# A change to a kernel

A Trainium2 kernel in raw Bass. Each change is traced through the code before it is run; then its result is given, and at the end why.

## The inputs

From the reference program:

~~~python
kernel_name = 'mk_gnn_preln_d4_gnn_r8_d888a6'
~~~

The reference program's inputs, by name, type and shape:

~~~text
x: float32 [6250, 256]
src: int32 [106250]
dst: int32 [106250]
edge_attr_64: float32 [106250, 64]
edge_weight: float32 [106250]
L0_gnn_fw1: float32 [256, 64]
L0_gnn_fb1: float32 [256]
L0_gnn_fw2: float32 [256, 256]
L0_gnn_fb2: float32 [256]
L0_gnn_w1: float32 [256, 256]
L0_gnn_w2: float32 [256, 256]
L0_gnn_b2: float32 [256]
L0_gnn_w3: float32 [256, 256]
L0_gnn_b3: float32 [256]
L1_gnn_W0: float32 [256, 256]
L1_gnn_att_src0: float32 [1, 8, 32]
L1_gnn_att_dst0: float32 [1, 8, 32]
L1_gnn_b0: float32 [256]
L1_gnn_W1: float32 [64, 256]
L1_gnn_att_src1: float32 [1, 1, 64]
L1_gnn_att_dst1: float32 [1, 1, 64]
L1_gnn_b1: float32 [64]
L2_gnn_W: float32 [256, 256]
L2_gnn_b: float32 [256]
L3_gnn_W1: float32 [256, 64]
L3_gnn_b1: float32 [64]
L3_gnn_g1: float32 [64]
L3_gnn_be1: float32 [64]
L3_gnn_W2: float32 [64, 2]
L3_gnn_b2: float32 [2]
L3_gnn_g2: float32 [2]
L3_gnn_be2: float32 [2]
L3_gnn_Wd: float32 [2, 256]
L3_gnn_bd: float32 [256]
~~~

## The kernel

This version passes the check below. Parts that the changes do not touch are left out, as marked.

~~~python
from contextlib import ExitStack, contextmanager
import concourse.bass as bass
from concourse import mybir
F32 = mybir.dt.float32
I32 = mybir.dt.int32
U32 = mybir.dt.uint32
U8 = mybir.dt.uint8
ALU = mybir.AluOpType
ACT = mybir.ActivationFunctionType
AX = mybir.AxisListType
P = 128
N = 6250
E = 106250
D = 256
KH = D // P
PLANES = KH + 1
RING = 3
ROWS = 8
AHEAD = 4
TURN = 2 * RING
TILES = 832
GT = 4
GROUPS = TILES // GT
NB = 4
ITERS = GROUPS // NB
CT = 4
CN = CT * P
CHUNKS = 13
NT = CHUNKS * CT
NP = CHUNKS * CN
PEEL = 5
PAD_DST = 6300
NW = NP
# ... lines 34 to 36 left out
H3 = 64
OC = 2
# ... lines 39 to 45 left out
SEG = GT * NB
RUN = GT * P
LANES = P // OC
LONG = 144
PAIRS = GROUPS - P * LONG // RUN
QUADS = -(-PAIRS // LANES)
# ... lines 52 to 56 left out
INPUTS = {
# ... lines 58 to 63 left out
    "gat_w": ([D, D], F32), "gat_w_t": ([D, D], F32), "att_src": ([D], F32), "att_dst": ([D], F32),
    "gat_b": ([D], F32), "mean_w": ([D, D], F32), "mean_b": ([D], F32),
    "gcn_w1": ([D, H3], F32), "gcn_b1": ([H3], F32), "gcn_g1": ([H3], F32), "gcn_be1": ([H3], F32),
    "gcn_w2": ([H3, OC], F32), "gcn_b2": ([OC], F32), "gcn_g2": ([OC], F32), "gcn_be2": ([OC], F32),
    "gcn_wd": ([OC, D], F32), "gcn_bd": ([D], F32),
}
# ... lines 70 to 76 stand in the diff
    def __init__(self, eng, sem, base=0):
        self.eng, self.sem, self.base, self.n = eng, sem, base, 0
    def link(self, instruction):
        instruction.then_inc(self.sem, 1)
        self.n += 1
        self.eng.wait_ge(self.sem, self.base + self.n)
def hold(eng, ph, sem, value):
    eng.wait_ge(sem, value)
    eng.sem_inc(ph.seen, 1)
class Phase:
    def __init__(self, nc, tag):
        self.nc, self.tag, self.stack, self.sems, self.free = nc, tag, ExitStack(), [], []
        self.seen = self.sem("seen")
# ... lines 90 to 95 left out
    def sb(self, name, shape, dtype=F32):
        return self.stack.enter_context(self.nc.sbuf_tensor(f"{self.tag}_{name}", shape, dtype))
    def ps(self, name, cols, rows=P):
        return self.stack.enter_context(self.nc.psum_tensor(f"{self.tag}_{name}", [rows, cols], F32))
    def sem(self, name, free=0):
        s = self.nc.alloc_semaphore(f"{self.tag}_{name}")
        self.sems.append(s)
        if free:
            self.free.append((s, free))
        return s
# ... lines 106 to 112 left out
def on_all(ap, n, rows=P):
# ... lines 114 to 121 left out
def staggered(eng, step, lag, count=CHUNKS, peel=CHUNKS):
# ... lines 123 to 148 left out
class Norm:
    def __init__(self, ph, shared, ring=2):
        self.ph, self.nc, self.shared, self.ring = ph, ph.nc, shared, ring
# ... lines 152 to 184 left out
    def deviations(self, act, c):
        act.wait_ge(self.mv_done, c.n + 1)
        self.nc.scalar.activation(self.std[c.p][:, :], self.mv[c.p][:, :, 1], ACT.Ln,
                                  bias=self.shared["eps"][:, 0:1]).then_inc(self.log_done, 1)
# ... lines 189 to 196 left out
        for lo, hi in BANKS:
# ... lines 198 to 211 left out
    ps = ph.ps(name, 2 * CT * D)
    return [ps[:, p * CT * D:(p + 1) * CT * D] for p in range(2)]
def wait_stored(eng, ph, stored, c, each=16):
# ... lines 215 to 220 left out
    for lo, hi in BANKS:
        last = nc.scalar.activation(flat[:, lo:hi], psO[c.p][:, lo:hi], ACT.Copy)
# ... lines 223 to 265 left out
                nc.vector.tensor_copy(sh["iota"][:, :], iota_i[:, :])
                nc.vector.tensor_copy(sh["part"][:, :], part_i[:, :])
# ... lines 268 to 280 left out
        runs = [ph.sb(f"runs{i}", [P, TILES], I32) for i in range(3)]
# ... lines 282 to 285 left out
        runs_in, cut_done, cut_out = ph.sem("runs_in"), ph.sem("cut_done"), ph.sem("cut_out")
# ... lines 287 to 369 left out
        nc.gpsimd.tensor_copy(idx[q][:, :], sh["src_sb"][:, bass.ds(it * SEG, SEG)]).then_inc(idx_done, 1)
# ... lines 371 to 392 left out
    return nc.vector.tensor_tensor(sel, sh["iota"][:, :].unsqueeze(1).to_broadcast([P, GT, P]),
                                   col.unsqueeze(2).to_broadcast([P, GT, P]), ALU.is_equal)
# ... lines 395 to 399 left out
        self.eng, self.sh, self.lag, self.body = eng, sh, lag, None
        self.regs = [eng.alloc_register(f"{tag}_base{t}") for t in range(NB * GT)]
# ... lines 402 to 432 left out
        rows = [ph.sb(f"rows{i}", [P, GT, D]) for i in range(NB)]
        idx = [ph.sb(f"idx{i}", [P, SEG], I32) for i in range(2)]
        sel = [ph.sb(f"sel{i}", [P, GT, P]) for i in range(NB)]
# ... lines 436 to 441 left out
        psa = ph.ps("psa", 1024)
        S = ph.sem
# ... lines 444 to 456 left out
        win_done = S("win_done", 2 * NB)
        added = S("added", GT)
# ... lines 459 to 527 left out
                def select(it, b, t):
                    g = it * NB + b
                    if t == 0:
                        dve.wait_ge(win_done, 2 * g + 2)
                    ins = nc.vector.tensor_scalar(sel[b][:, t, :], sh["iota"][:, :], sh["rel"][:, bass.ds(g * GT + t, 1)],
                                                  cut[:, bass.ds(g * GT + t, 1)], ALU.is_equal, ALU.mult)
                    if t == GT - 1:
                        ins.then_inc(sel_done, 1)
# ... lines 536 to 550 left out
                def add(it, b, bases, t):
                    g = it * NB + b
                    if t % 2 == 0:
                        dve.wait_ge(win_done, 2 * g + t // 2 + 2 * NB + 1)
                    dve.wait_ge(added, GT * g + t + GT)
                    a = acc[:, :, bass.ds(bases[t], P)]
                    nc.vector.tensor_tensor(a, a, psa[:, t * D:(t + 1) * D].rearrange("p (k r) -> p k r", k=KH),
                                            ALU.add).then_inc(added, 1)
# ... lines 559 to 604 left out
                    last = nc.tensor.matmul(psw[:, 0:D], sh["ones"][:, :], fw2[:, k, :], start=(k == 0), stop=(k == KH - 1))
# ... lines 606 to 667 left out
        S = ph.sem
# ... lines 669 to 805 left out
                    last = nc.tensor.matmul(psO[0][:, 0:D], sh["ones"][:, :], w3[:, k, :], start=(k == 0), stop=(k == KH - 1))
# ... lines 807 to 848 left out
def edges_gat(nc, dram, sh, acc):
    W2 = 2 * HEADS
    WC = W2 + 1
    DW = D + HEADS
# ... lines 853 to 857 left out
        rows = [ph.sb(f"rows{i}", [P, SEG, DW]) for i in range(RING)]
        sel = [ph.sb(f"sel{i}", [P, SEG, P]) for i in range(2)]
# ... lines 860 to 882 left out
        psa = ph.ps("psa", GT * 512)
        ends_at, lanes_at, fall_at = 0, 2 * SEG, 4 * SEG
        spread_at = fall_at + 1
        S = ph.sem
        acc_zero = S("acc_zero")
# ... lines 888 to 906 left out
        win_done = S("win_done", RING * NB * GT)
        added = S("added", GT)
        spare = [s[0:HEADS, :, :].rearrange("h t e -> h (t e)") for s in sel]
        one = spare[1][:, 0:TILES]
        row = {"first": ph.sb("row_first", [HEADS, TILES], I32), "last": spare[1][:, TILES:2 * TILES].bitcast(I32),
               "prev": spare[0][:, 0:TILES].bitcast(I32), "next": spare[0][:, TILES:2 * TILES].bitcast(I32)}
# ... lines 913 to 976 left out
                def select(c, b):
                    act.wait_ge(off_done, c.n * NB + b + 1)
                    s = sel[c.p][:, b * GT:(b + 1) * GT, :].rearrange("p t e -> p (t e)")
                    nc.scalar.activation(s, s, ACT.Relu, scale=-1.0, bias=1.0).then_inc(sel_done, 1)
# ... lines 981 to 1028 left out
                nc.vector.tensor_reduce(head_of[:, :], sh["ident"][:, :].rearrange("p (t h) -> p h t", h=HEADS), AX.X, ALU.add)
# ... lines 1030 to 1037 left out
                nc.vector.tensor_scalar(minus[:, :], sh["part"][:, :], -1.0, None, ALU.mult)
                nc.vector.tensor_scalar(minus0[:, :], sh["ident"][:, 0:1], -1.0, None, ALU.mult).then_inc(setup, 1)
# ... lines 1040 to 1172 left out
                    nc.tensor.transpose(val_ps, src_v[c.p][:, :], sh["ident"][:, :]).then_inc(val_done, 1)
# ... lines 1174 to 1187 left out
                    nc.tensor.transpose(val_ps, both[:, :], sh["ident"][:, :]).then_inc(max_ps, 1)
# ... lines 1189 to 1193 left out
                    nc.tensor.matmul(out, lrelu[1 - c.p][:, 1, (SEG - 1) * HEADS:SH], sh["ident"][:, P - 1:P],
                                     start=True, stop=False)
# ... lines 1196 to 1257 left out
def nodes_gat(nc, dram, sh, acc):
    W2 = 2 * HEADS
    DEEP = 3
    with Phase(nc, "n2") as ph:
# ... lines 1262 to 1266 left out
        top, den = (pair_of(ph, n, [P, CT, HEADS]) for n in ("top", "den"))
# ... lines 1268 to 1270 left out
        ps = ph.ps("psU", DEEP * CT * D)
# ... lines 1272 to 1274 left out
        S = ph.sem
# ... lines 1276 to 1292 left out
        with nc.Block() as block:
# ... lines 1294 to 1372 left out
            def _(dve):
# ... lines 1374 to 1432 left out
                def table(n):
# ... lines 1434 to 1458 left out
            def _(pe):
                pe.wait_ge(w_in, 32)
                def sums(n):
# ... lines 1462 to 1485 left out
                    project(nc, psU[n % DEEP], hT[n % 2], w).then_inc(mm_done, 1)
                def step(new, mid, old):
                    if new is not None:
                        sums(new)
                    if old is not None:
# ... lines 1491 to 1535 stand in the diff
                    eng.wait_ge(win_done, ROWS + mine[i - 2] + 1)
                eng.wait_ge(src_in[h][i % 2], 16 * (i // 2 + 1))
                for j in range(0, P, 16):
                    eng.load(regs, src_r[0:1, h, i % 2, j:j + 16])
                    for k, reg in enumerate(regs):
# ... lines 1541 to 1566 stand in the diff
                    for t in range(asked[g]):
                        tile = g * GT + t
                        nc.gpsimd.indirect_dma_start(
# ... lines 1570 to 1578 stand in the diff
                    nc.vector.tensor_tensor(sel[g % ROWS][:, :, :], iota_ps.unsqueeze(1).to_broadcast([P, GT, P]),
                                            col.unsqueeze(2).to_broadcast([P, GT, P]), ALU.is_equal).then_inc(sel_done, 1)
                def add(g):
# ... lines 1582 to 1605 stand in the diff
                    ch.link(nc.vector.tensor_tensor(upper[:, :], upper[:, :], psa[:, NT:2 * NT], ALU.subtract))
                    ch.link(nc.vector.tensor_tensor(ends[:, :], upper[:, :], psa[:, 0:NT], ALU.add))
# ... lines 1608 to 1654 stand in the diff
    MIX = 8
    SPANS = [-(-(-(-N // P) - j) // MIX) for j in range(MIX)]
    WIDE = SPANS[0] * H3
    PERIODS = GROUPS // PERIOD
    looks = [g for g in range(2 * PERIOD, PERIODS * PERIOD) if g % PERIOD % 2 == 0]
    look_of = {g: n for n, g in enumerate(looks)}
    mine = [[g for g in range(21 + 2 * h, GROUPS, 4 * PERIOD)] for h in range(2)]
    turn_of = {g: (h, i) for h in range(2) for i, g in enumerate(mine[h])}
    asked = [GT - (g in look_of or g in turn_of) for g in range(GROUPS)]
    rows_due = lambda g: 16 * sum(asked[g % ROWS:g + 1:ROWS])
    slot_of = lambda g: g // PERIOD % SLOTS
    table = dram["tab3"]
# ... lines 1667 to 1676 stand in the diff
                                                           for n in ("src", "dst", "prev", "lo", "hi"))
        tabs = ph.sb("tabs", [P, NT, H3])
        mix_b = ph.sb("mix_b", [P, SLOTS, 3, P])
        hot = [ph.sb(f"hot{i}", [P, MIX, P]) for i in range(BUFS)]
        part = [ph.sb(f"part{i}", [P, SPANS[0], H3]) for i in range(2)]
        own = [[ph.sb(f"own{h}{q}", [P, H3]) for q in range(2)] for h in range(2)]
        src_r = ph.sb("src_r", [1, 2, 2, P], I32)
        psa = ph.ps("psa", DEEP * GT * P)
        consts = ph.ps("consts", 512)
# ... lines 1686 to 1692 stand in the diff
        iota_in, sel_done = S("iota_in"), S("sel_done")
        tabs_in = S("tabs_in")
        mix_in = [S(f"mix_in{i}") for i in range(SLOTS)]
        hot_done, found_done, part_done, look_done = S("hot_done"), S("found_done"), S("part_done"), S("look_done")
        src_in = [[S(f"src_in{h}{q}") for q in range(2)] for h in range(2)]
        row_in = [[S(f"row_in{h}{q}") for q in range(2)] for h in range(2)]
        win_done = S("win_done", ROWS)
        added = S("added", DEEP * GT)
        by_tile = lambda g: psa[:, g % DEEP * GT * P:(g % DEEP + 1) * GT * P].rearrange("p (t n) -> p t n", n=P)
        found_of = lambda n: found[:, n % 2 * 512:n % 2 * 512 + WIDE]
        def first_indices(eng, h):
            regs = [eng.alloc_register(f"l3_row{h}{i}") for i in range(16)]
            fetch_indices(eng, h, 0)
            return regs
        def fetch_indices(eng, h, i):
            at = (mine[h][i] * GT + GT - 1) * P
            eng.dma_start(src_r[:, h, i % 2, :], dram["src_flat"][:, at:at + P]).then_inc(src_in[h][i % 2], 16)
        def fetch_rows(eng, h, regs, i):
            if i + 1 < len(mine[h]):
                fetch_indices(eng, h, i + 1)
            if i >= 2:
                eng.wait_ge(win_done, ROWS + mine[h][i - 2] + 1)
            eng.wait_ge(src_in[h][i % 2], 16 * (i // 2 + 1))
            for j in range(0, P, 16):
                eng.load(regs, src_r[0:1, h, i % 2, j:j + 16])
                for k, reg in enumerate(regs):
                    row = eng.snap(reg, min_val=0, max_val=NP - 1)
                    eng.dma_start(own[h][i % 2][j + k:j + k + 1, :], table[bass.ds(row, 1), :]).then_inc(row_in[h][i % 2], 16)
        ph.begin()
        with nc.Block() as block_:
            @block_.sync
# ... lines 1724 to 1735 stand in the diff
                        if earlier:
                            sp.wait_ge(hot_done, earlier[-1] + 1)
                    at = (k * PERIOD * GT + GT - 1) * P
                    apart = 2 * GT * P
                    for t in range(3):
                        sp.dma_start(mix_b[:, k % SLOTS, t, :],
                                     dram["mix_row"][:, at + t * apart:at + t * apart + P].broadcast_to([P, P])
                                     ).then_inc(mix_in[k % SLOTS], 16)
                for k in range(2, 4):
                    mixes(k)
                sp.wait_ge(bytes_out, 32)
# ... lines 1747 to 1769 left out
                            sp.dma_start(tile[c:c + 1, PAIRS:PAIRS + P], flat[:, far:far + (P - 1) * LONG + 1:LONG]
                                         ).then_inc(dst_in, 16)
                for i in range(len(mine[0])):
                    for k in range(4 * i + 4, min(4 * i + 8, PERIODS)):
                        mixes(k)
                    fetch_rows(sp, 0, regs, i)
# ... lines 1776 to 1784 stand in the diff
                    pool.wait_ge(win_done, g + 1)
                    for t in range(asked[g]):
                        tile = g * GT + t
                        nc.gpsimd.indirect_dma_start(
                            out=rows[g % ROWS][:, t, :], out_offset=None, in_=table[:, :],
                            in_offset=bass.IndirectOffsetOnAxis(ap=sh["src_sb"][:, tile:tile + 1].bitcast(U32), axis=0),
                        ).then_inc(gathered[g % ROWS], 16)
            @block_.vector
            def _(dve):
                regs = [dve.alloc_register(f"l3_base{t}") for t in range(GT)]
                def select(g):
                    dve.wait_ge(win_done, g + 1)
                    col = sh["rel"][:, g * GT:(g + 1) * GT]
                    nc.vector.tensor_tensor(sel[g % ROWS][:, :, :], iota_ps.unsqueeze(1).to_broadcast([P, GT, P]),
                                            col.unsqueeze(2).to_broadcast([P, GT, P]), ALU.is_equal).then_inc(sel_done, 1)
                def add(g):
                    bases = window_bases(dve, regs, sh, g)
                    dve.wait_ge(win_done, g + ROWS + 1)
                    for t in range(GT):
                        dve.wait_ge(added, GT * (g + DEEP) + t)
                        a = acc[:, bass.ds(bases[t], P)]
                        nc.vector.tensor_tensor(a, a, by_tile(g)[0:H3, t, :], ALU.add).then_inc(added, 1)
                def one_hots(n):
                    g = looks[n]
                    dve.wait_ge(mix_in[slot_of(g)], 48 * ((g // PERIOD - slot_of(g)) // SLOTS + (slot_of(g) >= 2)))
                    if n >= BUFS:
                        dve.wait_ge(found_done, n - BUFS + 1)
                    row = mix_b[:, slot_of(g), g % PERIOD // 2, :]
                    nc.vector.tensor_tensor(hot[n % BUFS][:, :, :], row.unsqueeze(1).to_broadcast([P, MIX, P]),
                                            at_ps.unsqueeze(2).to_broadcast([P, MIX, P]), ALU.is_equal).then_inc(hot_done, 1)
                def choose(n):
                    g = looks[n]
                    tile = g * GT + GT - 1
                    dve.wait_ge(found_done, n + 1)
                    nc.vector.scalar_tensor_tensor(out=part[n % 2][:, :, :],
                                                   in0=sh["iota"][:, 0:SPANS[0]].unsqueeze(2).to_broadcast([P, SPANS[0], H3]),
                                                   scalar=block[:, tile:tile + 1],
                                                   in1=found_of(n).rearrange("p (h n) -> p h n", n=H3),
                                                   op0=ALU.is_equal, op1=ALU.mult).then_inc(part_done, 1)
                    dve.wait_ge(part_done, n + 1)
                    nc.vector.tensor_reduce(rows[g % ROWS][:, GT - 1, :], part[n % 2][:, :, :].rearrange("p h n -> p n h"),
# ... lines 1826 to 1849 stand in the diff
                    nc.vector.tensor_scalar(long_lo[:, :], long_src[:, :], P - 1, None, ALU.bitwise_and)
                    nc.vector.tensor_scalar(long_hi[:, :], long_src[:, :], 7, None, ALU.logical_shift_right).then_inc(long_done, 1)
                    dve.wait_ge(long_done, 1)
                    nc.vector.scalar_tensor_tensor(out=long_row[:, :], in0=long_lo[:, :], scalar=float(NT), in1=long_hi[:, :],
                                                   op0=ALU.mult, op1=ALU.add).then_inc(long_done, 1)
# ... lines 1855 to 1858 left out
                    nc.vector.tensor_tensor(cont[:, :], first_r[:, :], prev_r[:, :], ALU.is_equal).then_inc(linked, 1)
                    dve.wait_ge(linked, 1)
                    nc.vector.tensor_tensor(one[:, :], one[:, :], cont[:, :], ALU.mult).then_inc(linked, 1)
                    dve.wait_ge(linked, 2)
                nc.vector.tensor_copy(iota_ps, sh["iota"][:, :]).then_inc(iota_in, 1)
                nc.vector.scalar_tensor_tensor(out=at_ps, in0=sh["iota"][:, 0:MIX], scalar=float(P),
                                               in1=sh["part"][:, 0:1].to_broadcast([P, MIX]),
                                               op0=ALU.mult, op1=ALU.add).then_inc(iota_in, 1)
                dve.wait_ge(iota_in, 2)
# ... lines 1868 to 1881 left out
            def _(pe):
                def look_up(n):
                    pe.wait_ge(hot_done, n + 1)
                    if n >= 2:
                        pe.wait_ge(part_done, n - 1)
                    for j in range(MIX):
                        last = nc.tensor.matmul(found_of(n)[:, 0:SPANS[j] * H3].rearrange("p (h n) -> p h n", n=H3),
                                                hot[n % BUFS][:, j, :], tabs[:, j:j + (SPANS[j] - 1) * MIX + 1:MIX, :],
                                                start=(j == 0), stop=(j == MIX - 1))
                    last.then_inc(found_done, 1)
                pe.wait_ge(tabs_in, 16)
                for g in range(GROUPS):
# ... lines 1894 to 1904 left out
                    for t in range(GT):
                        left = own[h][i % 2] if g in turn_of and t == GT - 1 else rows[b][:, t, :]
                        last = nc.tensor.matmul(by_tile(g)[0:H3, t, :], left[:, 0:H3], sel[b][:, t, :], start=True, stop=True)
                    last.then_inc(win_done, 1)
def nodes_mean(nc, dram, sh, acc, acc3, inv, dinv_c):
    DEEP = 4
    with Phase(nc, "n3") as ph:
        w = ph.sb("w", [P, KH, H3])
        X = [ph.sb(f"X{r}", [P, CT, D]) for r in range(DEEP)]
# ... lines 1914 to 1917 left out
        ps = ph.ps("psU", DEEP * CT * D)
        psU = [ps[:, r * CT * D:(r + 1) * CT * D] for r in range(DEEP)]
        S = ph.sem
# ... lines 1921 to 2079 left out
def edges_pairs(nc, dram, sh, acc3, dinv_r, last_edge, has, dinv_c, keep, one, cont, keep_long, long_row):
    W = NT * OC
    SP_N = SEG * P
    BUFS = 4
# ... lines 2084 to 2088 left out
    with Phase(nc, "l4") as ph:
# ... lines 2090 to 2098 left out
        hot = [ph.sb(f"hot{i}", [P, RUN]) for i in range(NB)]
        owns = ph.sb("owns", [P, 2 * NB, RUN])
        own = [owns[:, i, :] for i in range(2 * NB)]
# ... lines 2102 to 2106 left out
        spread = ph.sb("spread", [P, QUADS, LANES])
# ... lines 2108 to 2112 left out
        X = ph.sb("X", [P, NT, D])
# ... lines 2114 to 2121 left out
        S = ph.sem
# ... lines 2123 to 2132 left out
        w3_in, scaled, counted, mv_done, log3_done, std3_done, shift_done, h_done = (S(n) for n in (
            "w3_in", "scaled", "counted", "mv_done", "log3_done", "std3_done", "shift_done", "h_done"))
# ... lines 2135 to 2139 left out
        with nc.Block() as block:
# ... lines 2141 to 2217 left out
                def one_hots(q, turn):
                    it = turn * BUFS + q
                    act.wait_ge(bytes_in[q], turn * 32 + 32)
                    for b in range(NB - 1):
                        act.wait_ge(hot_act, it * (NB - 1) + b + 1)
                        nc.scalar.activation(dif[b][:, :], lo_b[q][:, b * RUN:(b + 1) * RUN], ACT.Abs,
                                             bias=minus[:, 0:1]).then_inc(dif_done, 1)
                        if b:
                            one_hot(it, b - 1)
                    one_hot(it, NB - 2)
# ... lines 2228 to 2245 left out
            def _(dve):
                ch = Chain(dve, link)
                nc.vector.tensor_scalar(minus[:, :], sh["part"][:, :], -1.0, None, ALU.mult).then_inc(setup, 1)
# ... lines 2249 to 2252 left out
                    nc.vector.tensor_reduce(pick[0:W, at:at + 1], sh["ident"][0:W, 0:W].rearrange("p (h c) -> p c h", c=OC)
                                            [:, c:c + 1, :], AX.X, ALU.add)
# ... lines 2255 to 2282 left out
                    nc.vector.tensor_scalar(hot[b][:, :], lo_b[q][:, b * RUN:(b + 1) * RUN], sh["part"][:, 0:1], None,
                                            ALU.is_equal).then_inc(hot_dve, 1)
# ... lines 2285 to 2346 left out
                ch.link(nc.vector.tensor_scalar(valid[:, full:full + 1, :], sh["part"][:, 0:1].unsqueeze(2).to_broadcast([P, 1, OC]),
                                                float(N % P), None, ALU.is_lt))
# ... lines 2349 to 2376 left out
                for c in range(CHUNKS):
                    dve.wait_ge(mm_done, c + 1)
                    rows = X[:, c * CT:(c + 1) * CT, :]
# ... lines 2380 to 2382 left out
            def _(pe):
# ... lines 2384 to 2391 left out
                def look_up(it, b):
                    g = it * NB + b
                    if b < NB - 1:
                        pe.wait_ge(hot_act, (it + 1) * (NB - 1) + b + 1)
                    else:
                        pe.wait_ge(hot_dve, it + 1)
                    pe.wait_ge(masked, g + 1 + NB)
                    nc.tensor.matmul(psg[:, b * RUN:(b + 1) * RUN], tab[:, :], hot[b][:, :],
                                     start=True, stop=True).then_inc(looked, 1)
# ... lines 2401 to 2417 left out
                nc.tensor.matmul(psg[0:OC, PAIRS:PAIRS + P], scan_long[:, :, LONG - 1], sh["ident"][:, :],
                                 start=True, stop=True).then_inc(ends_ps, 1)
                nc.tensor.transpose(psg[0:OC, RUN:RUN + P], of_col[:, :], sh["ident"][:, :]).then_inc(ends_ps, 1)
# ... lines 2421 to 2438 left out
                nc.tensor.matmul(psg[:, 0:W], sh["ones"][:, :], node[:, :, :].rearrange("p t c -> p (t c)"),
                                 start=True, stop=True).then_inc(y_sum, 1)
                pe.wait_ge(dev_done, 1)
                nc.tensor.matmul(psg[:, RUN:RUN + W], sh["ones"][:, :], sq[:, :, :].rearrange("p t c -> p (t c)"),
                                 start=True, stop=True).then_inc(dev_sum, 1)
# ... lines 2444 to 2462 left out
def bass_gnn_stack(nc, dram):
    with ExitStack() as ctx:
        def keep(name, shape, dtype=F32):
# ... lines 2466 to 2470 left out
        with nc.sbuf_tensor("acc0", [P, KH, NW], F32) as acc:
# ... lines 2472 to 2474 left out
        with nc.sbuf_tensor("acc1", [P, PLANES, NW], F32) as acc:
            edges_gat(nc, dram, sh, acc)
            nodes_gat(nc, dram, sh, acc)
        with ExitStack() as last:
            def late(name, shape, dtype=F32):
                return last.enter_context(nc.sbuf_tensor(name, shape, dtype))
            last_edge = late("last_edge", [P, NT], I32)
            inv, has, dinv_c = late("inv", [P, NT]), late("has", [P, NT]), late("dinv_c", [P, NT])
# ... lines 2483 to 2494 stand in the diff
        out = np.full((rows, *a.shape[1:]), value, a.dtype)
        out[:a.shape[0]] = a
        return out
    def cols(a):
        return np.ascontiguousarray(a.reshape(TILES, P).T)
# ... lines 2500 to 2535 left out
~~~

## The check

Each version is built for the chip and then run in the instruction-level simulator with its race detector on. The run must end, and the outputs must be finite and agree with the reference within bounds. A version can fail by a data race, a semaphore race, a deadlock, NaN or inf, wrong values, a read of memory that it has not written, or a refusal by the build. The simulator fills memory that was never written with NaN and refuses most reads of bytes that still belong to an earlier tile.

## Change 1, to the kernel above

~~~diff
--- before.py
+++ after.py
@@ -70,7 +70,7 @@
 SCRATCH = {
     "tab0": [NP, D], "x1": [NP, D], "tab1": [NP, D + HEADS], "pen": [2, TILES, P], "pen_h": [TILES * HEADS, 2, P], "att_tab": [NW, 2 * HEADS],
     "x2": [NP, D], "tab2": [NP, D], "x3": [NP, D], "tab3": [NP, H3],
-    "tab4": [NP, OC], "deg_row": [1, NP], "sums": [TILES * P, OC], "mix_row": [1, TILES * P],
+    "tab4": [NP, OC], "deg_row": [1, NP], "sums": [TILES * P, OC], "mix_row": [1, TILES * P], "dinv_row": [1, NP],
 }
 SCRATCH_BYTES = {"lo_row": [1, TILES * P], "hi_row": [1, TILES * P], "rel_row": [1, TILES * P]}
 class Chain:
@@ -1491,45 +1491,59 @@
                         turn(old)
                         product(old)
                 unrolled(step)
-def edges_rows(nc, dram, sh, tag, table, width, acc, deep, degree):
-    blocks = [(0, P), (P, P)] if width == D else [(0, width)]
-    wide = len(blocks) * P
-    rows_n = min(width, P)
-    LAG = deep - 1
-    BY_ROW = 10
+def edges_mean(nc, dram, sh, acc, tabs, block, inv, last_edge, has, dinv_c):
+    BY_ROW, PERIOD, FIRST, SLOTS = 10, 7, 14, 4
+    MIX = 8
+    BANKS_A = 5
+    LAG = 2
+    HIGHS = [-(-(-(-N // P) - j) // MIX) for j in range(MIX)]
+    ROUNDS = [(0, 2), (2, 4), (4, 6), (6, HIGHS[0])]
     first_at, apart = 20, (GROUPS - 24) // BY_ROW
     by_row = {g: h for h in range(2) for g in range(first_at + h * (apart // 2), first_at + h * (apart // 2) + apart * BY_ROW, apart)}
     turn_of = {g: (h, (g - first_at - h * (apart // 2)) // apart) for g, h in by_row.items()}
-    asked = [GT - (g in by_row) for g in range(GROUPS)]
+    looks = [g + (g in by_row) for g in range(FIRST, GROUPS - 2, PERIOD)]
+    look_of = {g: n for n, g in enumerate(looks)}
+    asked = [GT - (g in by_row or g in look_of) for g in range(GROUPS)]
     rows_due = lambda g: 16 * sum(asked[g % ROWS:g + 1:ROWS])
-    with Phase(nc, tag) as ph:
-        rows = [ph.sb(f"rows{i}", [P, GT, width]) for i in range(ROWS)]
+    round_at = {g - 6 + r: (n, r) for n, g in enumerate(looks) for r in range(len(ROUNDS))}
+    table = dram["tab2"]
+    with Phase(nc, "l2") as ph:
+        rows = [ph.sb(f"rows{i}", [P, GT, D]) for i in range(ROWS)]
         sel = [ph.sb(f"sel{i}", [P, GT, P]) for i in range(ROWS)]
-        dinv_r, inv, last_edge, has, dinv_c = degree
-        deg_c = ph.sb("deg_c", [P, NT])
+        runs, mixed, mix_f = ph.sb("runs", [P, TILES], I32), ph.sb("mixed", [P, TILES], I32), ph.sb("mix_f", [P, TILES])
+        mix_b = ph.sb("mix_b", [P, SLOTS, P])
+        hot = [ph.sb(f"hot{i}", [P, MIX, P]) for i in range(2)]
+        mask = [ph.sb(f"mask{i}", [P, HIGHS[0]]) for i in range(2)]
+        deg_c, deg_l = ph.sb("deg_c", [P, NT]), ph.sb("deg_l", [P, NT])
         upto, upper, ends = ph.sb("upto", [P, P]), ph.sb("upper", [P, NT]), ph.sb("ends", [P, NT])
-        deg_in, acc_zero, cols_done, cols_in = ph.sem("deg_in"), ph.sem("acc_zero"), ph.sem("cols_done"), ph.sem("cols_in")
-        counted, ranked, rooted, spread, roots = (ph.sem(n) for n in ("counted", "ranked", "rooted", "spread", "roots"))
-        psa = ph.ps("psa", deep * GT * wide)
-        iota_ps = ph.ps("iota_ps", 512)[:, 0:P]
+        own = [[ph.sb(f"own{h}{q}", [P, D]) for q in range(2)] for h in range(2)]
+        src_r = ph.sb("src_r", [1, 2, 2, P], I32)
+        psa = ph.ps("psa", BANKS_A * 512)
+        found = ph.ps("found", 1024)
+        consts = ph.ps("consts", 512)
+        iota_ps, at_ps = consts[:, 0:P], consts[:, P:P + MIX]
         S = ph.sem
+        deg_in, cols_done, cols_in, acc_zero = S("deg_in"), S("cols_done"), S("cols_in"), S("acc_zero")
+        counted, ranked, rooted, roots, roots_out = (S(n) for n in ("counted", "ranked", "rooted", "roots", "roots_out"))
+        runs_in, mix_done, mix_out, tabs_in = S("runs_in"), S("mix_done"), S("mix_out"), S("tabs_in")
+        mix_in = [S(f"mix_in{i}") for i in range(SLOTS)]
+        hot_done, found_done, chosen = S("hot_done"), S("found_done"), S("chosen")
         gathered = [S(f"gathered{i}") for i in range(ROWS)]
         iota_in, sel_done = S("iota_in"), S("sel_done")
-        own = [[ph.sb(f"own{h}{q}", [P, width]) for q in range(2)] for h in range(2)]
-        src_r = ph.sb("src_r", [1, 2, 2, P], I32)
         src_in = [[S(f"src_in{h}{q}") for q in range(2)] for h in range(2)]
         row_in = [[S(f"row_in{h}{q}") for q in range(2)] for h in range(2)]
         win_done = S("win_done", ROWS)
-        added = S("added", deep * GT)
-        by_tile = lambda g: psa[:, g % deep * GT * wide:(g % deep + 1) * GT * wide].rearrange("p (t n) -> p t n", n=wide)
-        def fetch_rows(eng, h):
-            regs = [eng.alloc_register(f"{tag}_row{h}{i}") for i in range(16)]
+        added = S("added", BANKS_A * 2)
+        bank_of = lambda g, t: (g * GT + t) // 2 % BANKS_A * 512 + t % 2 * D
+        def fetch_rows(eng, h, between):
+            regs = [eng.alloc_register(f"l2_row{h}{i}") for i in range(16)]
             mine = [g for g, (k, i) in turn_of.items() if k == h]
             def indices(i):
                 at = (mine[i] * GT + GT - 1) * P
                 eng.dma_start(src_r[:, h, i % 2, :], dram["src_flat"][:, at:at + P]).then_inc(src_in[h][i % 2], 16)
             indices(0)
             for i, g in enumerate(mine):
+                between(i)
                 if i + 1 < len(mine):
                     indices(i + 1)
                 if i >= 2:
@@ -1541,26 +1555,45 @@
                         row = eng.snap(reg, min_val=0, max_val=NP - 1)
                         eng.dma_start(own[h][i % 2][j + k:j + k + 1, :], table[bass.ds(row, 1), :]).then_inc(row_in[h][i % 2], 16)
         ph.begin()
-        with nc.Block() as block:
-            @block.sync
+        with nc.Block() as block_:
+            @block_.sync
             def _(sp):
                 with nc.allow_non_contiguous_dma(reason="one degree for each partition and node tile"):
                     sp.dma_start(deg_c[:, :], dram["deg_row"].rearrange("a (t p) -> p (a t)", p=P)).then_inc(deg_in, 16)
-                sp.wait_ge(deg_in, 16)
-                fetch_rows(sp, 0)
-            @block.scalar
+                sp.dma_start(deg_l[:, :], dram["deg_row"].rearrange("a (p t) -> (a p) t", p=P)).then_inc(deg_in, 16)
+                sp.dma_start(runs[:, :], dram["src_runs"][:, :]).then_inc(runs_in, 16)
+                sp.wait_ge(mix_done, 2)
+                sp.dma_start(dram["mix_row"].rearrange("a (p n) -> (a p) n", p=P), mix_f[:, :]).then_inc(mix_out, 16)
+                sp.wait_ge(roots, 1)
+                sp.dma_start(dram["dinv_row"].rearrange("a (p t) -> (a p) t", p=P), deg_l[:, :]).then_inc(roots_out, 16)
+                sp.wait_ge(mix_out, 16)
+                def mixes(n):
+                    if n >= SLOTS:
+                        sp.wait_ge(hot_done, n - SLOTS + 1)
+                    at = (looks[n] * GT + GT - 1) * P
+                    sp.dma_start(mix_b[:, n % SLOTS, :], dram["mix_row"][:, at:at + P].broadcast_to([P, P])
+                                 ).then_inc(mix_in[n % SLOTS], 16)
+                done = 3
+                for n in range(done):
+                    mixes(n)
+                def between(i):
+                    for n in range(3 * i + done, min(3 * i + done + 3, len(looks))):
+                        mixes(n)
+                fetch_rows(sp, 0, between)
+                sp.wait_ge(roots_out, 16)
+            @block_.scalar
             def _(act):
+                for t in range(0, NT, CHUNKS):
+                    act.dma_start(tabs[:, t:t + CHUNKS, :], table[t * P:(t + CHUNKS) * P, :].rearrange("(t p) n -> p t n", p=P)
+                                  ).then_inc(tabs_in, 16)
                 for k in range(KH):
                     last = nc.scalar.activation(acc[:, k, :], sh["iota"][:, 0:1].to_broadcast([P, NW]), ACT.Copy)
                 last.then_inc(acc_zero, 1)
-                act.wait_ge(deg_in, 16)
-                nc.scalar.activation(dinv_c[:, :], deg_c[:, :], ACT.Sqrt, bias=sh["ones"][:, 0:1]).then_inc(rooted, 1)
-                for c in range(CHUNKS):
-                    act.wait_ge(spread, c + 1)
-                    nc.scalar.activation(dinv_r[:, c * CN:(c + 1) * CN], psa[0:H3, (1 + c % 2) * CN:(2 + c % 2) * CN],
-                                         ACT.Copy).then_inc(roots, 1)
-                fetch_rows(act, 1)
-            @block.gpsimd
+                act.wait_ge(deg_in, 32)
+                nc.scalar.activation(dinv_c[:, :], deg_c[:, :], ACT.Sqrt, bias=sh["ones"][:, 0:1])
+                nc.scalar.activation(deg_l[:, :], deg_l[:, :], ACT.Sqrt, bias=sh["ones"][:, 0:1]).then_inc(rooted, 1)
+                fetch_rows(act, 1, lambda i: None)
+            @block_.gpsimd
             def _(pool):
                 for g in range(GROUPS):
                     pool.wait_ge(win_done, g + 1)
@@ -1570,9 +1603,9 @@
                             out=rows[g % ROWS][:, t, :], out_offset=None, in_=table[:, :],
                             in_offset=bass.IndirectOffsetOnAxis(ap=sh["src_sb"][:, tile:tile + 1].bitcast(U32), axis=0),
                         ).then_inc(gathered[g % ROWS], 16)
-            @block.vector
+            @block_.vector
             def _(dve):
-                regs = [dve.alloc_register(f"{tag}_base{t}") for t in range(GT)]
+                regs = [dve.alloc_register(f"l2_base{t}") for t in range(GT)]
                 def select(g):
                     dve.wait_ge(win_done, g + 1)
                     col = sh["rel"][:, g * GT:(g + 1) * GT]
@@ -1582,24 +1615,57 @@
                     bases = window_bases(dve, regs, sh, g)
                     dve.wait_ge(win_done, g + ROWS + 1)
                     for t in range(GT):
-                        dve.wait_ge(added, GT * (g + deep) + t)
-                        if width == D:
-                            a = acc[:, :, bass.ds(bases[t], P)]
-                            p = by_tile(g)[:, t, :].rearrange("p (k r) -> p k r", k=KH)
+                        dve.wait_ge(added, g * GT + t + BANKS_A * 2)
+                        a = acc[:, :, bass.ds(bases[t], P)]
+                        p = psa[:, bank_of(g, t):bank_of(g, t) + D].rearrange("p (k r) -> p k r", k=KH)
+                        nc.vector.tensor_tensor(a, a, p, ALU.add).then_inc(added, 1)
+                def one_hots(n):
+                    tile = looks[n] * GT + GT - 1
+                    dve.wait_ge(mix_in[n % SLOTS], 16 * (n // SLOTS + 1))
+                    if n >= 2:
+                        dve.wait_ge(found_done, len(ROUNDS) * (n - 1))
+                        dve.wait_ge(chosen, HIGHS[0] * (n - 1))
+                    nc.vector.tensor_scalar(mask[n % 2][:, :], sh["iota"][:, 0:HIGHS[0]], block[:, tile:tile + 1], None, ALU.is_equal)
+                    nc.vector.tensor_tensor(hot[n % 2][:, :, :], mix_b[:, n % SLOTS, :].unsqueeze(1).to_broadcast([P, MIX, P]),
+                                            at_ps.unsqueeze(2).to_broadcast([P, MIX, P]), ALU.is_equal).then_inc(hot_done, 1)
+                def choose(n, r):
+                    g = looks[n]
+                    out = rows[g % ROWS][:, GT - 1, :]
+                    lo, hi = ROUNDS[r]
+                    at = (n * len(ROUNDS) + r) % 2 * 512
+                    if r == 0:
+                        dve.wait_ge(hot_done, n + 1)
+                        dve.wait_ge(win_done, g + 1)
+                    dve.wait_ge(found_done, n * len(ROUNDS) + r + 1)
+                    for h in range(lo, hi):
+                        dve.wait_ge(chosen, HIGHS[0] * n + h)
+                        part = found[:, at + (h - lo) * D:at + (h - lo + 1) * D]
+                        if h == 0:
+                            nc.vector.tensor_scalar(out, part, mask[n % 2][:, 0:1], None, ALU.mult).then_inc(chosen, 1)
                         else:
-                            a = acc[:, bass.ds(bases[t], P)]
-                            p = by_tile(g)[0:rows_n, t, :]
-                        nc.vector.tensor_tensor(a, a, p, ALU.add).then_inc(added, 1)
+                            nc.vector.scalar_tensor_tensor(out=out, in0=part, scalar=mask[n % 2][:, h:h + 1], in1=out,
+                                                           op0=ALU.mult, op1=ALU.add).then_inc(chosen, 1)
+                def mixed_sources():
+                    dve.wait_ge(runs_in, 16)
+                    nc.vector.tensor_scalar(mixed[:, :], runs[:, :], MIX * P - 1, None, ALU.bitwise_and).then_inc(mix_done, 1)
+                    dve.wait_ge(mix_done, 1)
+                    nc.vector.tensor_copy(mix_f[:, :], mixed[:, :]).then_inc(mix_done, 1)
+                    dve.wait_ge(mix_done, 2)
+                    nc.vector.tensor_scalar(mixed[:, :], sh["src_sb"][:, :], 10, None, ALU.logical_shift_right).then_inc(mix_done, 1)
+                    dve.wait_ge(mix_done, 3)
+                    nc.vector.tensor_copy(block[:, :], mixed[:, :]).then_inc(mix_done, 1)
+                    dve.wait_ge(mix_done, 4)
                 def degrees():
                     ch = Chain(dve, cols_done)
                     nc.vector.tensor_scalar(upto[:, :], sh["iota"][:, :], sh["part"][:, 0:1], None, ALU.is_ge).then_inc(cols_in, 1)
-                    dve.wait_ge(deg_in, 16)
+                    dve.wait_ge(deg_in, 32)
                     ch.link(nc.vector.tensor_scalar_max(inv[:, :], deg_c[:, :], 1.0))
                     ch.link(nc.vector.reciprocal(inv[:, :], inv[:, :]))
                     ch.link(nc.vector.tensor_scalar(has[:, :], deg_c[:, :], 0.0, None, ALU.is_gt))
                     ch.link(nc.vector.tensor_tensor(inv[:, :], inv[:, :], has[:, :], ALU.mult))
                     dve.wait_ge(rooted, 1)
-                    nc.vector.reciprocal(dinv_c[:, :], dinv_c[:, :]).then_inc(cols_in, 1)
+                    nc.vector.reciprocal(dinv_c[:, :], dinv_c[:, :])
+                    nc.vector.reciprocal(deg_l[:, :], deg_l[:, :]).then_inc(roots, 1)
                     dve.wait_ge(counted, 1)
                     ch.link(nc.vector.tensor_tensor_scan(upper[:, :], sh["ones"][:, 0:NT], psa[:, NT:2 * NT], -1.0,
                                                          ALU.mult, ALU.add))
@@ -1608,47 +1674,69 @@
                     nc.vector.tensor_scalar_max(last_edge[:, :], ends[:, :], 0.0).then_inc(ranked, 1)
                     dve.wait_ge(acc_zero, 1)
                 nc.vector.tensor_copy(iota_ps, sh["iota"][:, :]).then_inc(iota_in, 1)
-                dve.wait_ge(iota_in, 1)
-                for g in range(GROUPS):
-                    select(g)
+                nc.vector.scalar_tensor_tensor(out=at_ps, in0=sh["iota"][:, 0:MIX], scalar=float(P),
+                                               in1=sh["part"][:, 0:1].to_broadcast([P, MIX]),
+                                               op0=ALU.mult, op1=ALU.add).then_inc(iota_in, 1)
+                dve.wait_ge(iota_in, 2)
+                for g in range(GROUPS + LAG):
+                    if g < GROUPS:
+                        select(g)
+                    if g == 0:
+                        mixed_sources()
                     if g == LAG - 1:
                         degrees()
+                    if g + 8 in look_of:
+                        one_hots(look_of[g + 8])
+                    if g - 1 in round_at:
+                        choose(*round_at[g - 1])
                     if g >= LAG:
                         add(g - LAG)
-                for g in range(GROUPS - LAG, GROUPS):
-                    add(g)
-            @block.tensor
+            @block_.tensor
             def _(pe):
                 pe.wait_ge(cols_in, 1)
-                pe.wait_ge(deg_in, 16)
+                pe.wait_ge(deg_in, 32)
                 nc.tensor.matmul(psa[:, 0:NT], upto[:, :], deg_c[:, :], start=True, stop=True)
                 nc.tensor.matmul(psa[:, NT:2 * NT], sh["ones"][:, :], deg_c[:, :], start=True, stop=True).then_inc(counted, 1)
-                pe.wait_ge(cols_in, 2)
-                for c in range(CHUNKS):
-                    if c >= 2:
-                        pe.wait_ge(roots, c - 1)
-                    for t in range(CT):
-                        at = (1 + c % 2) * CN + t * P
-                        last = nc.tensor.matmul(psa[0:H3, at:at + P], dinv_c[:, c * CT + t:c * CT + t + 1].to_broadcast([P, H3]),
-                                                sh["ident"][:, :], start=True, stop=True)
-                    last.then_inc(spread, 1)
-                pe.wait_ge(roots, CHUNKS)
                 pe.wait_ge(ranked, 1)
+                def look_up(n, r):
+                    lo, hi = ROUNDS[r]
+                    k = n * len(ROUNDS) + r
+                    if n == 0 and r == 0:
+                        pe.wait_ge(tabs_in, 16 * CT)
+                    pe.wait_ge(hot_done, n + 1)
+                    if r >= 2:
+                        pe.wait_ge(chosen, HIGHS[0] * n + ROUNDS[r - 2][1])
+                    elif n:
+                        pe.wait_ge(chosen, HIGHS[0] * (n - 1) + ROUNDS[r + 2][1])
+                    users = [j for j in range(MIX) if HIGHS[j] > lo]
+                    for j in users:
+                        top = min(hi, HIGHS[j])
+                        first = j + lo * MIX
+                        last = nc.tensor.matmul(found[:, k % 2 * 512:k % 2 * 512 + (top - lo) * D].rearrange("p (h n) -> p h n", n=D),
+                                                hot[n % 2][:, j, :], tabs[:, first:first + (top - lo - 1) * MIX + 1:MIX, :],
+                                                start=(j == users[0]), stop=(j == users[-1]))
+                    last.then_inc(found_done, 1)
                 for g in range(GROUPS):
                     b = g % ROWS
+                    if g in round_at:
+                        look_up(*round_at[g])
                     pe.wait_ge(sel_done, g + 1)
                     pe.wait_ge(gathered[b], rows_due(g))
+                    if g in look_of:
+                        pe.wait_ge(chosen, HIGHS[0] * (look_of[g] + 1))
                     if g in by_row:
                         h, i = turn_of[g]
                         pe.wait_ge(row_in[h][i % 2], 16 * P * (i // 2 + 1))
-                    pe.wait_ge(added, GT * (g + 1))
                     for t in range(GT):
-                        left = rows[b][:, t, :] if t < asked[g] else own[h][i % 2]
-                        for k, (f, n) in enumerate(blocks):
-                            last = nc.tensor.matmul(by_tile(g)[0:n, t, k * P:(k + 1) * P], left[:, f:f + n], sel[b][:, t, :],
+                        if t % 2 == 0:
+                            pe.wait_ge(added, g * GT + t + 2)
+                        left = own[h][i % 2] if g in by_row and t == GT - 1 else rows[b][:, t, :]
+                        for k in range(KH):
+                            at = bank_of(g, t) + k * P
+                            last = nc.tensor.matmul(psa[:, at:at + P], left[:, k * P:(k + 1) * P], sel[b][:, t, :],
                                                     start=True, stop=True)
                     last.then_inc(win_done, 1)
-def edges_gcn(nc, dram, sh, acc, keep, one, cont, keep_long, long_row):
+def edges_gcn(nc, dram, sh, acc, dinv_r, block, keep, one, cont, keep_long, long_row):
     DEEP, BUFS = 5, 3
     LAG = DEEP - 1
     PERIOD, SLOTS = 5, 8
@@ -1667,10 +1755,8 @@
     with Phase(nc, "l3") as ph:
         rows = [ph.sb(f"rows{i}", [P, GT, H3]) for i in range(ROWS)]
         sel = [ph.sb(f"sel{i}", [P, GT, P]) for i in range(ROWS)]
-        runs, low, high, mixed = (ph.sb(n, [P, TILES], I32) for n in ("runs", "low", "high", "mixed"))
+        runs, low, high = (ph.sb(n, [P, TILES], I32) for n in ("runs", "low", "high"))
         low_b, high_b = ph.sb("low_b", [P, TILES], U8), ph.sb("high_b", [P, TILES], U8)
-        mix_f = ph.sb("mix_f", [P, TILES])
-        block = ph.sb("block", [P, TILES])
         dst_l, prev_l = ph.sb("dst_l", [P, QUADS, RUN], I32), ph.sb("prev_l", [P, QUADS, RUN], I32)
         first_r, prev_r, last_r = (ph.sb(n, [OC, CHAIN], I32) for n in ("first_r", "prev_r", "last_r"))
         long_src, long_dst, long_prev, long_lo, long_hi = (ph.sb(f"long_{n}", [P, LONG], I32)
@@ -1686,7 +1772,7 @@
         iota_ps, at_ps = consts[:, 0:P], consts[:, P:P + MIX]
         found = ph.ps("found", 1024)
         S = ph.sem
-        runs_in, bytes_done, bytes_out, mix_done, mix_out = (S(n) for n in ("runs_in", "bytes_done", "bytes_out", "mix_done", "mix_out"))
+        runs_in, bytes_done, bytes_out, dinv_in = (S(n) for n in ("runs_in", "bytes_done", "bytes_out", "dinv_in"))
         cleared_l, dst_in, linked = S("cleared_l"), S("dst_in"), S("linked")
         long_in, long_done = S("long_in"), S("long_done")
         gathered = [S(f"gathered{i}") for i in range(ROWS)]
@@ -1724,12 +1810,9 @@
             def _(sp):
                 sp.dma_start(runs[:, :], dram["src_runs"][:, :]).then_inc(runs_in, 16)
                 regs = first_indices(sp, 0)
-                sp.wait_ge(mix_done, 2)
-                sp.dma_start(dram["mix_row"].rearrange("a (p n) -> (a p) n", p=P), mix_f[:, :]).then_inc(mix_out, 16)
                 for i, (name, half) in enumerate((("lo_row", low_b), ("hi_row", high_b))):
                     sp.wait_ge(bytes_done, i + 3)
                     sp.dma_start(dram[name].rearrange("a (p n) -> (a p) n", p=P), half[:, :]).then_inc(bytes_out, 16)
-                sp.wait_ge(mix_out, 16)
                 def mixes(k):
                     if k >= SLOTS:
                         earlier = [look_of[g] for g in looks if g // PERIOD == k - SLOTS]
@@ -1776,9 +1859,11 @@
             @block_.scalar
             def _(act):
                 act.dma_start(tabs[:, :, :], table.rearrange("(t p) n -> p t n", p=P)).then_inc(tabs_in, 16)
+                act.dma_start(dinv_r[:, :], dram["dinv_row"].broadcast_to([H3, NP])).then_inc(dinv_in, 16)
                 regs = first_indices(act, 1)
                 for i in range(len(mine[1])):
                     fetch_rows(act, 1, regs, i)
+                act.wait_ge(dinv_in, 16)
             @block_.gpsimd
             def _(pool):
                 for g in range(GROUPS):
@@ -1826,24 +1911,16 @@
                                             AX.X, ALU.add).then_inc(look_done, 1)
                 def blocks_of_sources():
                     dve.wait_ge(runs_in, 16)
-                    nc.vector.tensor_scalar(mixed[:, :], runs[:, :], MIX * P - 1, None, ALU.bitwise_and).then_inc(mix_done, 1)
-                    dve.wait_ge(mix_done, 1)
-                    nc.vector.tensor_copy(mix_f[:, :], mixed[:, :]).then_inc(mix_done, 1)
                     nc.vector.tensor_scalar(low[:, :], runs[:, :], P - 1, None, ALU.bitwise_and).then_inc(bytes_done, 1)
                     nc.vector.tensor_scalar(high[:, :], runs[:, :], 7, None, ALU.logical_shift_right).then_inc(bytes_done, 1)
                     dve.wait_ge(bytes_done, 2)
                     nc.vector.tensor_copy(low_b[:, :], low[:, :]).then_inc(bytes_done, 1)
                     nc.vector.tensor_copy(high_b[:, :], high[:, :]).then_inc(bytes_done, 1)
-                    dve.wait_ge(mix_done, 2)
-                    nc.vector.tensor_scalar(mixed[:, :], sh["src_sb"][:, :], 10, None, ALU.logical_shift_right).then_inc(mix_done, 1)
-                    dve.wait_ge(mix_done, 3)
-                    nc.vector.tensor_copy(block[:, :], mixed[:, :]).then_inc(mix_done, 1)
                     nc.vector.memset(dst_l[:, :, :], 0)
                     nc.vector.memset(prev_l[:, :, :], 0)
                     for r in (first_r, prev_r, last_r):
                         last = nc.vector.memset(r[:, :], 0)
                     last.then_inc(cleared_l, 1)
-                    dve.wait_ge(mix_done, 4)
                 def same_destination():
                     dve.wait_ge(long_in, 48)
                     nc.vector.tensor_tensor(keep_long[:, :], long_dst[:, :], long_prev[:, :], ALU.is_equal)
@@ -2483,12 +2560,15 @@
             keep_on = late("keep_on", [P, QUADS, RUN])
             one_dst, cont = late("one_dst", [OC, CHAIN]), late("cont", [OC, CHAIN])
             keep_long, long_row = late("keep_long", [P, LONG]), late("long_row", [P, LONG], I32)
-            with nc.sbuf_tensor("dinv_r", [H3, NW], F32) as dinv_r, nc.sbuf_tensor("acc3", [H3, NW], F32) as acc3:
-                with nc.sbuf_tensor("acc2", [P, KH, NW], F32) as acc:
-                    edges_rows(nc, dram, sh, "l2", dram["tab2"], D, acc, 3, (dinv_r, inv, last_edge, has, dinv_c))
-                    nodes_mean(nc, dram, sh, acc, acc3, inv, dinv_c)
-                edges_gcn(nc, dram, sh, acc3, keep_on, one_dst, cont, keep_long, long_row)
-                edges_pairs(nc, dram, sh, acc3, dinv_r, last_edge, has, dinv_c, keep_on, one_dst, cont, keep_long, long_row)
+            block = late("block", [P, TILES])
+            region = late("region", [P, 2, NW])
+            acc3, dinv_r = region[0:H3, 0, :], region[0:H3, 1, :]
+            with nc.sbuf_tensor("acc2", [P, KH, NW], F32) as acc:
+                tabs = region[:, :, :].rearrange("p a n -> p (a n)").rearrange("p (t n) -> p t n", n=D)
+                edges_mean(nc, dram, sh, acc, tabs, block, inv, last_edge, has, dinv_c)
+                nodes_mean(nc, dram, sh, acc, acc3, inv, dinv_c)
+            edges_gcn(nc, dram, sh, acc3, dinv_r, block, keep_on, one_dst, cont, keep_long, long_row)
+            edges_pairs(nc, dram, sh, acc3, dinv_r, last_edge, has, dinv_c, keep_on, one_dst, cont, keep_long, long_row)
 def layout(i):
     import numpy as np
     def padded(a, rows, value=0):
~~~

### Trace

1. The diff, in order.
- SCRATCH gains `dinv_row` [1, NP].
- `edges_rows` becomes `edges_mean`: new `looks`, `round_at`, `tabs`, `mix_b`, `hot`, `mask`, `deg_l`. PSUM is `psa` (5 banks), `found` (2) and `consts` (1).
- `fetch_rows` takes a callback `between(i)`, called first on each trip.
- SP writes `mix_row` and `dinv_row`, then loads `mix_b` through `mixes`. ACT loads `tabs` and roots `deg_l`.
- DVE gains `one_hots`, `choose` and `mixed_sources`. PE gains `look_up` and loses the spreading of `dinv_c`.
- `edges_gcn` loses `mixed`, `mix_f` and `block`, and loads `dinv_r` from `dinv_row`.
- The top level allocates `block` and `region`, and aliases `acc3`, `dinv_r` and `tabs` onto `region`.

2. PSUM. `psa` is 5 * 512 columns, `found` 1024 and `consts` 512: 5 + 2 + 1 = 8 banks of 512 fp32, which is the whole of PSUM in the Trainium skill's PSUM page. Does PE overwrite a `psa` bank too early? Pair p = (4g + t)/2 uses bank p % 5. `pe.wait_ge(added, g * GT + t + 2)` less the free 10 means 4g + t - 8 adds, exactly through the last tile of pair p - 5. The adds on DVE wait for the whole group through `win_done`. Closed.

3. Lookup arithmetic. N = 6250 gives 49 node tiles, so HIGHS = [7, 6, 6, 6, 6, 6, 6, 6]. Rounds are 2, 2, 2 and 1 blocks wide, at most 512 columns, one bank. For j = 7, lo = 4 the slice is tabs 39 and 47, below 52. In round 3 only j = 0 is a user, so `start` and `stop` are both set on it. `at_ps` = 128j + p matches `src & 1023`, and `block` = src >> 10 is h. The row recovered is (j + 8h) * 128 + p. Closed.

4. Operands and chains in `choose`. `scalar_tensor_tensor` has one PSUM tensor (`part`) and one SBUF tensor (`out`), within the one-PSUM-input rule. Each step waits `chosen` at HIGHS[0] * n + h, so the read of `out` follows the preceding write's completion. `mask` precedes `hot` on DVE, and `choose` waits `hot_done` at r == 0. The `found` bank is reused only after `ROUNDS[r - 2][1]` or the preceding look's `ROUNDS[r + 2][1]` blocks are chosen. Closed.

5. Setup. `tabs_in` gets four DMAs, 64 = 16 * CT, waited in full. `deg_in` gets 32 and every wait asks for 32. `mix_done` reaches 2 in DVE iteration 0. `roots` comes in iteration 1 after `rooted` and after `cols_in`, so SP passes both waits and reaches `mixes`. `mix_row` and `dinv_row` are awaited by SP before its part ends. Closed.

6. Lists. by_row for h = 0 is 20, 38, 56, 74, 92, ..., 182; for h = 1 it is 29, 47, ..., 191. The looks start 14, 21, 28, 35, 42, 49, 57 (56 is a row group), 63, 70, 77, 84, 91, 98, 105. Index 13 is 105. `asked` is 3 in both sorts of group; tile 3 comes from `own` or from `choose`. The four rounds of a look fall at g - 6 to g - 3, and looks lie at least 6 apart, so no key of `round_at` collides. Closed.

7. Can DVE and PE stall each other at LAG = 2? PE group g, t = 2, needs 4g - 6 adds, that is two of group g - 2, which DVE does in iteration g. `choose` in iteration g needs the lookup at the top of PE trip g - 1, after group g - 2. The look group's own `chosen` wait is met in DVE iteration g - 2. Closed for these two engines alone.

8. Can SP's mix loads stall behind one-hots that need a row SP has not fetched? SP runs `between(i)` before anything else in trip i, and its last load is n = 3i + 5, with `sp.wait_ge(hot_done, n - SLOTS + 1)`. That needs `one_hots(n - 4)`, in DVE iteration looks[n - 4] - 8. The row group of trip i is 20 + 18i. Without its row PE stops there, and DVE stops in iteration 22 + 18i at `add`, on `dve.wait_ge(win_done, g + ROWS + 1)`.
- i = 0: n = 5 needs one_hots(1), look 21, iteration 13; DVE may reach 22. It passes.
- i = 1: n = 8 needs one_hots(4), look 42, iteration 34; limit 40. It passes.
- i = 2: n = 11 needs one_hots(7), look 63, iteration 55; limit 58. It passes.
- i = 3: n = 14 needs one_hots(10), look 84, iteration 76; limit 76. `one_hots` stands before `add` in the iteration, so it just passes.
- i = 4: n = 17 needs `hot_done` 14, one_hots(13), look 105, iteration 97; limit 94.

9. Trip i = 4 followed exactly. n = 15 and n = 16 need hot_done 12 and 13: one_hots(11) in iteration 83 and one_hots(12) in iteration 90, both reachable. Then SP waits for 14. PE in trip 92 runs `pe.wait_ge(row_in[h][i % 2], 16 * P * (i // 2 + 1))`, here row_in[0][0] >= 6144. Trips 0 and 2 have supplied only 4096. The other 2048 come from `eng.dma_start(own[h][i % 2]...)` in SP's trip 4, which follows the blocked `between(4)`. DVE in iteration 94 runs `add(92)` and waits win_done >= 101, which PE never reaches. Iteration 97 is never started, so hot_done stays at 13.

10. Is there another way out? `row_in[0][...]` is incremented only by `fetch_rows` with h = 0, which only SP runs; ACT serves h = 1. `hot_done` is incremented only by `one_hots`, in DVE program order. `mix_b` has SLOTS = 4, so the wait threshold stands. The cycle SP → DVE → PE → SP is closed on every schedule. The cause is the rate: three loads per 18 groups against looks every 7 groups lets SP run ahead until its wait crosses its own row.

11. Remaining places. `region` replaces two tensors of the same width. `tabs` is last read in `edges_mean`, and `dinv_r` is written later, in `edges_gcn`, from `dinv_row`. The SBUF total of the phase rests on shared tensors whose lines are left out and cannot be formed. In `edges_gcn` the printed uses of the removed semaphores are all removed.

12. Weighing. The arithmetic, banks and local ordering close. The certain fault is SP's wait at n = 17, which should leave SP, DVE and PE waiting on each other at group 92 before any output. The only earlier way to fail would be a build refusal for space, which the printed lines do not show. Forecast: deadlock.

Verdict before the run: it deadlocks (chance of passing: 3 in 100).

### Result

The version deadlocked.

~~~text
DeadlockException: Deadlock detected!
simulate(): machine quiescent with 5 timeline(s) still parked — deadlock:
  Core 0: PE waits for SP, SP waits for DVE, DVE waits for PE.
  The program has branches, so an instruction said to be still to come may never run.
  Core 0: PE is stuck at I-45142 (EventSemaphore, just before kernel.py:1736): l2_row_in00 (Sem135) is 4096 and must be >= 6144. SP I-18290 (DMACopy, kernel.py:1556) would add 16, but comes 5 instructions after I-18279, where SP is stuck; 383 more instructions would add to it.
  Core 0: SP is stuck at I-18279 (DMACopy, kernel.py:1574): l2_hot_done (Sem118) is 13 and must be >= 14. DVE I-39170 (TensorTensor, kernel.py:1629) would add 1, but comes 46 instructions after I-39046, where DVE is stuck; 14 more instructions would add to it.
  Core 0: DVE is stuck at I-39046 (EventSemaphore, just before kernel.py:1646): l2_found_done (Sem119) is 49 and must be >= 50. PE I-45161 (Matmult, kernel.py:1715) would add 1, but comes 17 instructions after I-45142, where PE is stuck; 62 more instructions would add to it.
  Core 0: PL is stuck at I-34059 (RegisterMove, just before kernel.py:1602): l2_win_done (Sem139) is 100 and must be >= 101. PE I-45151 (Matmult, kernel.py:1736) would add 1, but comes 8 instructions after I-45142, where PE is stuck; 115 more instructions would add to it.
  ... the rest is left out
~~~

## Trying a fix

Steps 8 to 10 found it: SP holds `l2_hot_done` 13 for 14, PE `l2_row_in00` 4096 for 6144. DVE stops at `l2_found_done` 49 for 50, in `choose` of iteration 94, just before step 9's `add(92)`. The loads must follow the groups; four `mix_b` slots then suffice.

~~~diff
--- before.py
+++ after.py
@@ -1578,6 +1578,8 @@
                     mixes(n)
                 def between(i):
-                    for n in range(3 * i + done, min(3 * i + done + 3, len(looks))):
-                        mixes(n)
+                    top = first_at + i * apart + PERIOD * SLOTS
+                    for n, g in enumerate(looks):
+                        if top - apart < g <= top:
+                            mixes(n)
                 fetch_rows(sp, 0, between)
                 sp.wait_ge(roots_out, 16)
~~~

Trip i now loads looks in (30 + 18i, 48 + 18i]. A load waits for a one-hot at or before iteration 13 + 18i, while DVE can reach 22 + 18i without that trip's row. Looks 14, 21 and 28 are loaded beforehand, and trip 9 covers through 210, past the last look, 203. Loads still precede their one-hots. The remaining risk is a later fault in values or races that the deadlock hid; passing is likely. Chance of passing: 83 in 100.

The patched version passed the check.

The patched version passed, so the deadlock is gone and no later fault shows in the check; it was not run on a chip. The patch cures the fault: each load now belongs to the trip whose groups are near its look, and the four slots and their waits stay. It gives up some of SP's run-ahead. `done = 3` must still match the lower bound 30 of trip 0 by hand.

## Why change 1 failed

A queue may wait on a consumer only for progress that the consumer can make without the data which that queue still has to issue. The rule comes from the order of the code: `between(i)` stands before the row DMAs of trip i. Before the change SP's `fetch_rows(sp, 0)` held no wait for `one_hots`, so no such cycle could close.

A chip would hang too: the cycle is in program-ordered semaphore waits, and the Trainium skill's page on debugging hangs lists unsatisfiable waits as a kernel-level cause.

The trace in hindsight. Steps 8 and 9 decided it: the reachable limit for each trip, then the counts, which the message repeats.

Step 9 has one false place: "DVE in iteration 94 runs `add(92)` and waits win_done >= 101". `choose` stands before `add`. Key 93 is round 1 of look 98, so DVE stops earlier in iteration 94, on `found_done`. The wait for 101 that the message reports is Pool's, for group 100. The cycle is unchanged, because PE's `look_up(12, 1)` lies in trip 93.

Step 8's general sentence that DVE stops at `add` is false in the same way for i = 1, 2 and 4: keys 39, 57 and 93 of `round_at` put a `choose` before `add` in iterations 40, 58 and 94, and its lookup lies one PE trip past the row group. The limits 22 + 18i still hold, because `one_hots` stands before `choose`.

The result settles step 12's doubt about space: the build went through. Step 11 left the SBUF total open for left-out lines and guessed nothing. The pass of the patched version bears out the steps that closed the arithmetic, the banks and the setup, as far as the check reaches.

To carry over. Where one queue issues both ring-buffer prefetches and the data its consumers block on, compute for every trip, not only the first few, which consumer iteration each slot wait needs and whether it can be reached without that trip's own data. Here the prefetch of 3 per 18 groups outran looks every 7 groups only at the fifth trip.
